# A change to a kernel

A Trainium2 kernel in Tile. Each change is traced through the code before it is run; then its result is given, and at the end why.

## The inputs

From the reference program:

~~~python
kernel_name = 'mk_xattn_seq_d4_seqx_r8_71b4a1'
~~~

The reference program's inputs, by name, type and shape:

~~~text
x: float32 [8, 256, 128]
ctx_512: float32 [8, 64, 64]
mask_BxSxS_ik0: int32 [8, 256, 256]
mask_Bx1xS2_if1: int32 [8, 1, 64]
L0_xattn_Wq: float32 [128, 128]
L0_xattn_Wk: float32 [128, 64]
L0_xattn_Wv: float32 [128, 64]
L0_xattn_Wo: float32 [128, 128]
L0_xattn_gate_w1: float32 [64, 192]
L0_xattn_gate_b1: float32 [64]
L0_xattn_gate_w2: float32 [1, 64]
L0_xattn_gate_b2: float32 [1]
L0_xattn_ent_w: float32 [1, 128]
L0_xattn_ent_b: float32 [1]
L0_xattn_ln_scale: float32 [128]
L0_xattn_ln_bias: float32 [128]
L0_xattn_mem_pos_embed: float32 [1, 64, 128]
L1_xattn_Wq: float32 [128, 128]
L1_xattn_bq: float32 [128]
L1_xattn_Wk: float32 [64, 128]
L1_xattn_bk: float32 [128]
L1_xattn_Wv: float32 [64, 128]
L1_xattn_bv: float32 [128]
L1_xattn_Wo: float32 [128, 128]
L1_xattn_bo: float32 [128]
L2_xattn_norm_g: float32 [128]
L2_xattn_norm_b: float32 [128]
L2_xattn_sa_kv: float32 [6, 128, 2048]
L2_xattn_sa_q: float32 [6, 128, 1024]
L2_xattn_sa_ow: float32 [6, 1024, 128]
L2_xattn_sa_ob: float32 [6, 128]
L2_xattn_ca_kv: float32 [6, 64, 2048]
L2_xattn_ca_q: float32 [6, 128, 1024]
L2_xattn_ca_ow: float32 [6, 1024, 128]
L2_xattn_ca_ob: float32 [6, 128]
L2_xattn_ff_w1: float32 [6, 128, 512]
L2_xattn_ff_b1: float32 [6, 512]
L2_xattn_ff_w2: float32 [6, 512, 128]
L2_xattn_ff_b2: float32 [6, 128]
L2_xattn_pre_g: float32 [6, 128]
L2_xattn_pre_b: float32 [6, 128]
L3_xattn_Wq: float32 [128, 128]
L3_xattn_bq: float32 [128]
L3_xattn_Wk: float32 [64, 128]
L3_xattn_bk: float32 [128]
L3_xattn_Wv: float32 [64, 128]
L3_xattn_bv: float32 [128]
L3_xattn_gamma: float32 [128]
L3_xattn_beta: float32 [128]
~~~

## The kernel

This version passes the check below. Parts that the changes do not touch are left out, as marked.

~~~python
from contextlib import ExitStack
import concourse.bass as bass
import concourse.tile as tile
from concourse import mybir
from concourse.masks import make_identity
from concourse._compat import with_exitstack
F32 = mybir.dt.float32
I32 = mybir.dt.int32
BF16 = mybir.dt.bfloat16
AF = mybir.ActivationFunctionType
ALU = mybir.AluOpType
AX = mybir.AxisListType
PSUM = bass.MemoryType.PSUM
P = 128
B, S, D = 8, 256, 128
M, DM = 64, 64
NL, H, HD, FF = 6, 16, 64, 512
HC = H * HD // P
NT = B * S // P
QT = S // P
BIG = 1.0e30
@with_exitstack
def tile_xattn_stack(ctx: ExitStack, tc: tile.TileContext, io, out: bass.AP):
    nc = tc.nc
    const = ctx.enter_context(tc.tile_pool(name="const", bufs=1))
    wpool = ctx.enter_context(tc.tile_pool(name="wpool", bufs=1))
    act = ctx.enter_context(tc.tile_pool(name="act", bufs=2))
    small = ctx.enter_context(tc.tile_pool(name="small", bufs=4))
    heap = ctx.enter_context(tc.tile_pool(name="heap", bufs=1))
    psum = ctx.enter_context(tc.tile_pool(name="psum", bufs=4, space=PSUM))
    counter = [0]
    def uniq(base):
        counter[0] += 1
        return f"{base}_{counter[0]}"
    def two_banks(base):
        return psum.tile([P, 1024], F32, tag="ps", name=uniq(base))
    def one_bank(base):
        return two_banks(base)[:, :512]
    def tp_tile():
        return one_bank("tp")
    def mm_tile():
        return one_bank("mm")
    def big(tag, bufs=4, shape=(P, 1024), dtype=F32):
        return heap.tile(list(shape), dtype, tag=tag, name=uniq(tag), bufs=bufs)
    def sb(shape, tag, bufs=2, pool=None):
        return (pool or act).tile(shape, F32, tag=tag, name=uniq(tag), bufs=bufs)
    def sm(shape, tag):
        return small.tile(shape, F32, tag=tag, name=uniq(tag))
    def load_const(name, shape):
        t_ = const.tile(shape, F32, tag=name, name=name)
        nc.sync.dma_start(out=t_, in_=io[name])
        return t_
    def bcast_rows(name, parts=P):
        v = io[name]
        t_ = const.tile([parts, v.shape[0]], F32, tag=name, name=name)
        nc.sync.dma_start(out=t_, in_=v.partition_broadcast(parts))
        return t_
    def column(name):
        v = io[name]
        t_ = const.tile([v.shape[0], 1], F32, tag=name, name=name)
        nc.sync.dma_start(out=t_, in_=v.unsqueeze(1))
        return t_
    room = {
        "first": [sb([P, 4096], "eTc", 2, heap), 0],
# ... lines 65 to 68 left out
    def place(where, n, rows=P):
        whole, used = room[where]
        room[where][1] = used + n
        assert used + n <= whole.shape[-1]
        return whole[:rows, used : used + n]
    def load_into(where, name, rows, n, queue=None):
        t_ = place(where, n, rows)
        (queue or nc.sync).dma_start(out=t_, in_=io[name])
        return t_
    def bcast_into(where, name):
        t_ = place(where, D)
        nc.sync.dma_start(out=t_, in_=io[name].partition_broadcast(P))
        return t_
    ident = const.tile([P, P], F32, tag="ident", name="ident")
    make_identity(nc, ident)
    t = const.tile([P, NT, D], F32, tag="t", name="t")
    x_v = io["x"].rearrange("b (j p) d -> p (b j) d", p=P)
    ctx2 = const.tile([P, B, M], F32, tag="ctx2", name="ctx2")
# ... lines 87 to 105 left out
    mask_in = []
    for i, tag in enumerate("kkqq"):
        mask_in.append(big(tag, shape=(P, 2, QT, S), dtype=I32))
        nc.sync.dma_start(out=mask_in[i], in_=mask_v[:, 2 * i : 2 * i + 2])
    ln0_g = column("L0_ln_scale")
# ... lines 111 to 120 left out
    norm_b = column("L2_norm_b")
    pre_g = load_const("L2_pre_gT", [D, NL])
    pre_b = load_const("L2_pre_bT", [D, NL])
    ff_b1 = load_const("L2_ff_b1T", [P, NL, FF // P])
    w3q = load_const("L3_Wq", [D, D])
    w3k = load_const("L3_Wk", [DM, D])
# ... lines 127 to 132 left out
    mhalf = const.tile([P, QT], F32, tag="mhalf", name="mhalf")
    nc.gpsimd.memset(mhalf, -0.5)
    ones = const.tile([B, P], F32, tag="ones", name="ones")
    nc.gpsimd.memset(ones, 1.0)
    tiny = const.tile([B, 1], F32, tag="tiny", name="tiny")
    nc.gpsimd.memset(tiny, 1e-9)
    hmask = const.tile([P, H], F32, tag="hmask", name="hmask")
    nc.gpsimd.memset(hmask, 1.0)
    nc.gpsimd.affine_select(
        out=hmask, in_=hmask, compare_op=ALU.is_ge, fill=0.0, base=0,
        pattern=[[-8, H]], channel_multiplier=1,
    )
    nc.gpsimd.affine_select(
        out=hmask, in_=hmask, compare_op=ALU.is_ge, fill=0.0, base=7,
        pattern=[[8, H]], channel_multiplier=-1,
    )
    hmask8 = const.tile([P, 8], F32, tag="hmask8", name="hmask8")
    for r in range(2):
        rows = slice(64 * r, 64 * r + 64)
        nc.vector.tensor_copy(hmask8[rows], hmask[rows, 8 * r : 8 * r + 8])
    cmask = const.tile([P, 4], F32, tag="cmask", name="cmask")
    nc.gpsimd.memset(cmask, 1.0)
    nc.gpsimd.affine_select(
        out=cmask, in_=cmask, compare_op=ALU.is_ge, fill=0.0, base=0,
        pattern=[[-32, 4]], channel_multiplier=1,
    )
    nc.gpsimd.affine_select(
        out=cmask, in_=cmask, compare_op=ALU.is_ge, fill=0.0, base=31,
        pattern=[[32, 4]], channel_multiplier=-1,
    )
    W = {}
    def load_sa(l):
        sk = sb([D, H * HD], "w_sk", 1, wpool)
        nc.sync.dma_start(out=sk, in_=io["L2_sa_kv"][l][:, : H * HD])
        sv = sb([D, 4, 2, 2 * HD], "w_sv", 1, wpool)
        sv_v = io["L2_sa_kv"][l][:, H * HD :].rearrange("p (g a x) -> p a g x", g=2, a=4)
        for a in range(4):
            nc.sync.dma_start(out=sv[:, a], in_=sv_v[:, a])
        sq = sb([D, H * HD], "w_sq", 1, wpool)
        nc.sync.dma_start(out=sq, in_=io["L2_sa_q"][l])
        sow = sb([P, HC, D], "w_sow", 1, wpool)
        nc.sync.dma_start(out=sow, in_=io["L2_sa_ow"][l].rearrange("(c p) d -> p c d", p=P))
        ob = sb([P, D], "w_sob", 1, wpool)
        nc.sync.dma_start(out=ob, in_=io["L2_sa_ob"][l].partition_broadcast(P))
        W["sa", l] = (sk, sv, sq, sow, ob)
    def load_ca(l):
        ckv = sb([P, H * HD], "w_ckv", 1, wpool)
        for i in range(2):
            nc.sync.dma_start(
                out=ckv[DM * i : DM * i + DM],
                in_=io["L2_ca_kv"][l][:, H * HD * i : H * HD * (i + 1)],
            )
        cq = sb([D, H * HD], "w_cq", 1, wpool)
        nc.sync.dma_start(out=cq, in_=io["L2_ca_q"][l])
        cow = sb([P, HC, D], "w_cow", 1, wpool)
        nc.sync.dma_start(out=cow, in_=io["L2_ca_ow"][l].rearrange("(c p) d -> p c d", p=P))
        ob = sb([P, D], "w_cob", 1, wpool)
        nc.sync.dma_start(out=ob, in_=io["L2_ca_ob"][l].partition_broadcast(P))
        W["ca", l] = (ckv, cq, cow, ob)
    def load_ff(l):
        w1 = sb([D, FF], "w_f1", 1, wpool)
        nc.sync.dma_start(out=w1, in_=io["L2_ff_w1"][l])
        w2 = sb([P, FF // P, D], "w_f2", 1, wpool)
        nc.sync.dma_start(out=w2, in_=io["L2_ff_w2"][l].rearrange("(c p) d -> p c d", p=P))
        ob = sb([P, D], "w_fb", 1, wpool)
        nc.sync.dma_start(out=ob, in_=io["L2_ff_b2"][l].partition_broadcast(P))
        W["ff", l] = (w1, w2, ob)
    dram = ctx.enter_context(tc.tile_pool(name="dram", bufs=1, space=bass.MemoryType.DRAM))
    mask_d = dram.tile([B, S, S], BF16, tag="mask_d", name="mask_d")
    mask_dv = mask_d.rearrange("b (x q) k -> b q x k", q=32)
    def load_mask(b):
        nm = act.tile([P, S // 32, S], BF16, tag="nm", name=uniq("nm"), bufs=2)
        for a in range(4):
            nc.sync.dma_start(out=nm[32 * a : 32 * a + 32], in_=mask_dv[b])
        return nm
    nm2 = const.tile([P, B, M], BF16, tag="nm2", name="nm2")
    nc.vector.memset(nm2, 0.0)
    ones0 = const.tile([P, 32], BF16, tag="ones0", name="ones0")
    nc.vector.memset(ones0, 0.0)
    nc.vector.memset(ones0[0:1], 1.0)
    def stats(xin, eps):
        st = sm([P, QT, 6], "st")
        mv = sm([P, QT, 2], "mv")
        for j in range(QT):
            nc.vector.bn_stats(st[:, j, :], xin[:, j, :])
            nc.vector.bn_aggr(mv[:, j, :], st[:, j, :])
        ve = sm([P, QT], "ve")
        nc.gpsimd.tensor_scalar(ve, mv[:, :, 1], eps, None, ALU.add)
        rstd = sm([P, QT], "rstd")
        nc.gpsimd.tensor_tensor(rstd, ve, mhalf, ALU.pow)
        return mv, rstd
    def tt(b):
        return t[:, QT * b : QT * (b + 1), :]
    plan = {}
    def at(tick, phase, fn):
        plan.setdefault(tick, []).append((phase, fn))
    def copy_to(out_, in_, on_vector=False):
        if on_vector:
            nc.vector.tensor_copy(out_, in_)
        else:
            nc.scalar.copy(out_, in_)
    def residual(b, bias):
        tb = sb([P, QT, D], "tb", 3)
        nc.gpsimd.tensor_tensor(
            tb, tt(b), bias.unsqueeze(1).to_broadcast([P, QT, D]), ALU.add
        )
        return tb
    def values_of(b, wvo):
        ps = two_banks("mm").rearrange("p (r k x) -> p r k x", r=2, k=2)
# ... lines 242 to 251 left out
        vw = big("v", shape=(P, 2, 2, 2, D))
        nc.scalar.copy(
            vw.rearrange("p r k g d -> p (r k g d)"), ps.rearrange("p r k x -> p (r k x)")
        )
        return vw
    def plan_weights_64(tick, qt, qT, keys, values, mask, take):
        tl = {}
        def scores():
            sc = two_banks("sc").rearrange("p (q x) -> p q x", q=4)
            if mask is None:
                for i in range(4):
                    for a in range(4):
# ... lines 264 to 273 left out
                        )
                tl["sc"] = sc.rearrange("p q x -> p (q x)")
                return
            for q in range(4):
# ... lines 278 to 285 left out
                for a in range(4):
# ... lines 287 to 289 left out
                    )
            tl["sc"] = sc.rearrange("p q x -> p (q x)")
        def lower():
            sc = tl.pop("sc")
            e = big("e", shape=(P, 16, M))
            nc.scalar.copy(e.rearrange("p h k -> p (h k)"), sc)
            m = sm([P, 16], "m16")
            nc.vector.tensor_reduce(m, sc.rearrange("p (h k) -> p h k", k=M), AX.X, ALU.max)
            nc.gpsimd.tensor_tensor(
                e, e, m.unsqueeze(2).to_broadcast([P, 16, M]), ALU.subtract
            )
            tl["e"] = e
        def exps():
            nc.scalar.activation(tl["e"], tl["e"], AF.Exp)
        def divide():
            r = sm([P, 16], "r16")
            nc.vector.tensor_reduce(r, tl["e"], AX.X, ALU.add)
            nc.vector.reciprocal(r, r)
            nc.gpsimd.tensor_tensor(
                tl["e"], tl["e"], r.unsqueeze(2).to_broadcast([P, 16, M]), ALU.mult
            )
        def turn():
            e = tl.pop("e").rearrange("p (q h) (k x) -> p (h k) q x", q=4, x=32)
            eT = big("k" if mask is None else "o", shape=(P, 8, 4, 32))
            for i in range(2):
                nc.vector.transpose(eT[:, 4 * i : 4 * i + 4], e[:, 4 * i : 4 * i + 4])
            tl["eT"] = eT
        def sums_by_head():
            ps = mm_tile()
            eT, vw = tl.pop("eT"), values()
            for k in range(2):
                for j in range(4):
                    nc.tensor.matmul(
                        ps[32 * j : 32 * j + 32, :P], lhsT=vw[:, 4 * k + j, :],
                        rhs=eT[:, 2 * j + k].rearrange("p q x -> p (q x)"),
                        start=(k == 0), stop=(k == 1),
                    )
            tl["oT"] = sb([P, P], "o0", 3)
            nc.scalar.copy(tl["oT"], ps[:, :P])
        def outputs():
            ps = mm_tile()
            nc.tensor.matmul(
                ps[:, :D], lhsT=tl.pop("oT"), rhs=S0["wo"], start=True, stop=True
            )
            take(ps)
        def sums():
            ps = mm_tile()
            eT, vw = tl.pop("eT"), values()
            for s in range(8):
                g, r, k = s // 4, s // 2 % 2, s % 2
                nc.tensor.matmul(
                    ps[:, :D], lhsT=eT[:, s].rearrange("p q x -> p (q x)"),
                    rhs=vw[:, r, k, g, :], start=(s == 0), stop=(s == 7),
                )
            take(ps)
        at(tick, 1, scores)
        at(tick, 2, lower)
        at(tick + 1, 2.4, divide)
        at(tick + 2, 2.5, turn)
        if mask is None:
            at(tick + 1, 2.05, exps)
            at(tick + 3, 3.0, sums_by_head)
            at(tick + 3, 4.6, outputs)
        else:
            at(tick, 8, exps)
            at(tick + 3, 3.0, sums)
    S0 = {}
    def keys(w, out_, bias=None):
        ps = mm_tile()
        nc.tensor.matmul(
            ps, lhsT=w, rhs=ctx_all.rearrange("p b m -> p (b m)"), start=True, stop=True
        )
        if bias is None:
            nc.vector.tensor_tensor(
                out_, ps.rearrange("p (b m) -> p b m", b=B),
                posT.unsqueeze(1).to_broadcast([D, B, M]), ALU.add,
            )
        else:
            nc.vector.tensor_scalar(
                out_, ps.rearrange("p (b m) -> p b m", b=B), bias, None, ALU.add
            )
    def small_keys(where, w, bias=None):
        out_ = place(where, B * M).rearrange("p (b m) -> p b m", b=B)
        keys(w, out_, bias)
        return out_
    xT = place("first", B * S)
    gate = const.tile([P, NT], F32, tag="gate", name="gate")
    flag = const.tile([P, B], F32, tag="flag", name="flag")
    nflag = const.tile([P, B], F32, tag="nflag", name="nflag")
    cg = const.tile([64, B], F32, tag="cg", name="cg")
    def turn_x(c):
        ps = tp_tile()
        for j in range(4):
            nc.tensor.transpose(ps[:, j * P : (j + 1) * P], t[:, 4 * c + j, :], ident)
        copy_to(xT[:, c * 512 : (c + 1) * 512], ps, c % 2 == 0)
    def keys_l0():
        S0["k0T"] = small_keys("second", w0k)
    def logits():
        esel = place("second", B * B).rearrange("p (a b) -> p a b", a=B)
        nc.vector.memset(esel, 0.0)
        for b in range(B):
            nc.vector.tensor_copy(esel[:, b, b : b + 1], entw)
        lg_ps = mm_tile()
        for b in range(B):
            nc.tensor.matmul(
                lg_ps[:B, :S], lhsT=esel[:, b, :], rhs=xT[:, b * S : (b + 1) * S],
                start=(b == 0), stop=(b == B - 1),
            )
        S0["lg"] = [big("e")]
        lg, aw, law = (S0["lg"][0][:B, i * S : (i + 1) * S] for i in range(3))
        nc.vector.tensor_scalar(lg, lg_ps[:B, :S], entb, None, ALU.add)
        lmax = sm([B, 1], "lmax")
        nc.vector.tensor_reduce(lmax, lg, AX.X, ALU.max, negate=True)
        lsum = sm([B, 1], "lsum")
        nc.scalar.activation(aw, lg, AF.Exp, bias=lmax, accum_out=lsum)
        nc.vector.reciprocal(lsum, lsum)
        nc.vector.tensor_scalar(aw, aw, lsum, None, ALU.mult)
        S0["lg"] += [aw, law]
    def entropy():
        _, aw, law = S0.pop("lg")
        nc.scalar.activation(law, aw, AF.Ln, bias=tiny)
        nc.vector.tensor_mul(law, law, aw)
        nent = sm([B, 1], "lmax")
        nc.vector.tensor_reduce(nent, law, AX.X, ALU.add)
        read = sm([B, 1], "read")
        nc.vector.tensor_scalar(read, nent, -1.0, None, ALU.is_lt)
        S0["rdiag"] = sm([B, B], "rdiag")
        nc.vector.tensor_scalar(S0["rdiag"], ident[:B, :B], read, None, ALU.mult)
    def pool_context():
        S0["pooled"] = sm([DM, B], "pooled")
        nc.vector.tensor_reduce(S0["pooled"], ctx_all, AX.X, ALU.add)
        nc.vector.tensor_scalar(S0["pooled"], S0["pooled"], 1.0 / M, None, ALU.mult)
    def gate_context():
        cg_ps = mm_tile()
        nc.tensor.matmul(cg_ps[:64, :B], lhsT=w1b, rhs=S0["pooled"], start=True, stop=True)
        nc.vector.tensor_scalar(cg, cg_ps[:64, :B], b1g, None, ALU.add)
    def gate_inputs():
        S0["h"] = []
        for half in range(2):
            ps = two_banks("mm")
            for i in range(2):
                c = 2 * half + i
                nc.tensor.matmul(
                    ps[:64, i * 512 : (i + 1) * 512], lhsT=w1a,
                    rhs=xT[:, c * 512 : (c + 1) * 512], start=True, stop=True,
                )
            S0["h"].append(ps)
    def gate_hidden():
        S0["hs"] = [big("k"), big("k")]
        for b in range(B):
            h = S0["hs"][b // 4][:64, (b % 4) * S : (b % 4 + 1) * S]
            ps = S0["h"][b // 4][:64, (b % 4) * S : (b % 4 + 1) * S]
            nc.scalar.activation(h, ps, AF.Sigmoid, bias=cg[:, b : b + 1])
            nc.vector.scalar_tensor_tensor(h, ps, cg[:, b : b + 1], h, ALU.add, ALU.mult)
    def gates():
        ps = mm_tile()
        for n in range(NT):
            nc.tensor.matmul(
                ps[:, n : n + 1], lhsT=S0["hs"][n // 8][:64, (n % 8) * P : (n % 8 + 1) * P],
                rhs=w2g, start=True, stop=True,
            )
        nc.scalar.activation(gate, ps[:, :NT], AF.Sigmoid, bias=b2g)
    def flags():
        ps = mm_tile()
        nc.tensor.matmul(ps[:, :B], lhsT=ones, rhs=S0["rdiag"], start=True, stop=True)
        nc.vector.tensor_copy(flag, ps[:, :B])
        nc.vector.tensor_scalar(nflag, flag, -1.0, 1.0, ALU.mult, ALU.add)
    def turn_outputs():
        perm = place("first", P)
        nc.gpsimd.tensor_copy(
            perm.rearrange("p (j a f) -> p j a f", j=4, a=4),
            ident.rearrange("p (a j f) -> p j a f", j=4, a=4),
        )
        ps = mm_tile()
        nc.tensor.matmul(ps[:, :D], lhsT=perm, rhs=w0o, start=True, stop=True)
        S0["wo"] = place("first", D)
        nc.vector.tensor_copy(S0["wo"], ps[:, :D])
    def fold_l1():
        scale = float(D) ** -0.5
        k1T = S0["k1T"] = small_keys("third", w1k, b1k)
        tps = tp_tile()
        nc.tensor.transpose(tps[:, :P], w1q, ident)
        wqT = place("second", P)
        nc.scalar.mul(wqT, tps[:, :P], scale)
        S0["wqT"] = wqT
    def fold_l1_keys():
        scale = float(D) ** -0.5
        k1T, wqT = S0["k1T"], S0["wqT"]
        ps = mm_tile()
        nc.tensor.matmul(
            ps, lhsT=wqT, rhs=k1T.rearrange("p b m -> p (b m)"), start=True, stop=True
        )
        S0["K1q"] = place("third", B * M).rearrange("p (b m) -> p b m", b=B)
        nc.scalar.copy(S0["K1q"].rearrange("p b m -> p (b m)"), ps)
        S0["bqb"] = place("fourth", P)
        nc.vector.tensor_scalar(S0["bqb"], b1q.to_broadcast([P, P]), scale, None, ALU.mult)
    def fold_l1_values():
        tps = tp_tile()
        nc.tensor.transpose(tps[:, :DM], w1v, ident[:DM, :DM])
        wvT = place("second", DM)
        nc.scalar.copy(wvT, tps[:, :DM])
        bvb = place("second", P)
        nc.vector.tensor_copy(bvb, b1v.to_broadcast([P, P]))
        S0["wvT"], S0["bvb"] = wvT, bvb
    def fold_l1_outputs():
        wvT, bvb = S0["wvT"], S0["bvb"]
        ps = two_banks("mm")
        nc.tensor.matmul(ps[:DM, :D], lhsT=wvT, rhs=w1o, start=True, stop=True)
        nc.tensor.matmul(ps[:, 512 : 512 + D], lhsT=bvb, rhs=w1o, start=True, stop=True)
        wvo = place("second", D)
        bvo = place("second", D)
        nc.scalar.copy(wvo[:DM], ps[:DM, :D])
        nc.scalar.copy(bvo, ps[:, 512 : 512 + D])
        S0["wvo1"], S0["bvo"] = wvo, bvo
    def values_l1():
        ps = two_banks("mm")
        for j in range(QT):
            for b in range(B):
# ... lines 508 to 510 left out
                )
        S0["VW1"] = sb([P, B, D], "AT", 1, heap)
        nc.vector.tensor_tensor(
            S0["VW1"], ps.rearrange("p (b d) -> p b d", b=B),
            S0["bvo"].unsqueeze(1).to_broadcast([P, B, D]), ALU.add,
        )
    def mask_keys():
        mi = big("q", dtype=I32)
        mi = mi[0:1, : B * M].rearrange("p (b m) -> p b m", b=B)
        nc.sync.dma_start(out=mi, in_=io["mask_Bx1xS2_if1"].rearrange("b o m -> o b m"))
        nc.vector.tensor_scalar(nm2[0:1], mi, 0.0, -BIG, ALU.is_equal, ALU.mult)
    mask_bf = []
    def mask(i):
        if i % 2 == 0:
            mask_bf.append(big("v", shape=(P, 4, QT, S), dtype=BF16))
        nc.vector.tensor_scalar(
            mask_bf[i // 2][:, 2 * (i % 2) : 2 * (i % 2) + 2], mask_in[i], 0.0, -BIG,
            ALU.is_equal, ALU.mult,
        )
    def store_masks():
        for i in range(2):
            nc.sync.dma_start(
                out=mask_d[4 * i : 4 * i + 4].rearrange("b (h p) k -> p b h k", p=P),
                in_=mask_bf[i],
            )
    def plan_start():
        at(-4, 0, lambda: turn_x(0))
        at(-4, 1, keys_l0)
        at(-4, 2, pool_context)
        for c in range(1, 4):
            at(0, 3.1 + 0.1 * c, lambda c=c: turn_x(c))
        at(0, 3.6, gate_context)
        at(1, 3.0, gate_inputs)
        at(1, 3.1, gate_hidden)
        at(1, 3.2, turn_outputs)
        for i in range(4):
            at(1, 8.5, lambda i=i: mask(i))
        at(1, 8.6, store_masks)
        at(2, 3.4, gates)
        at(2, 3.6, logits)
        at(3, 4, entropy)
        at(3, 4.1, fold_l1)
        at(4, 4, flags)
        at(4, 4.1, fold_l1_keys)
        at(5, 4, fold_l1_values)
        at(6, 4, fold_l1_outputs)
        at(7, 4, values_l1)
        at(16, 6, mask_keys)
    def plan_l0(b, T):
        st = {}
        def queries():
            ps = mm_tile()
            nc.tensor.matmul(
                ps[:, :S], lhsT=w0q, rhs=xT[:, b * S : (b + 1) * S], start=True, stop=True
            )
            st["q"] = sb([P, QT, D], "xn", 3).rearrange("p a d -> p (a d)")
            nc.scalar.mul(st["q"], ps[:, :S], 8.0 ** -0.5)
        def spread_keys():
            st["k"] = big("q", shape=(D, 8, M))
            nc.gpsimd.tensor_tensor(
                st["k"], S0["k0T"][:, b].unsqueeze(1).to_broadcast([D, 8, M]),
                hmask8.unsqueeze(2).to_broadcast([D, 8, M]), ALU.mult,
            )
        def make_values():
            ps = mm_tile()[:, : 2 * 32].rearrange("p (k x) -> p k x", k=2)
            for k in range(2):
                for a in range(4):
# ... lines 578 to 581 left out
                    )
            st["VW"] = big("v")[:, :256].rearrange("p (s x) -> p s x", x=32)
            nc.vector.tensor_tensor(
                st["VW"].rearrange("p s (a f) -> p s a f", a=4),
                ps.rearrange("p k (j f) -> p (k j) f", j=4).unsqueeze(2).to_broadcast(
                    [P, 8, 4, 8]
                ),
                cmask.unsqueeze(1).unsqueeze(3).to_broadcast([P, 8, 4, 8]), ALU.mult,
            )
        def add(qt, ps):
            if qt == 0:
                st["y"] = sb([P, QT, D], "y")
            n = QT * b + qt
            nc.vector.scalar_tensor_tensor(
                st["y"][:, qt, :], ps[:, :D], gate[:, n : n + 1], t[:, n, :], ALU.mult, ALU.add
            )
        def moments():
            mv, rstd = stats(st["y"], 1e-5)
            nm = sm([P, QT], "nm")
            nc.gpsimd.tensor_tensor(nm, mv[:, :, 0], rstd, ALU.mult)
            st["nm"], st["rstd"] = sm([P, QT], "nm0"), rstd
            nc.gpsimd.tensor_scalar(st["nm"], nm, -1.0, None, ALU.mult)
        def normal():
            y = st["y"]
            for j in range(QT):
                nc.scalar.activation(
                    y[:, j, :], y[:, j, :], AF.Identity, scale=st["rstd"][:, j : j + 1],
                    bias=st["nm"][:, j : j + 1],
                )
            st["kept"] = sb([P, QT, D], "tb", 3)
            nc.scalar.mul(st["kept"], tt(b), nflag[:, b : b + 1])
        def scaled():
            ps = tp_tile()
            y = st.pop("y")
            for j in range(QT):
                nc.tensor.transpose(ps[:, j * P : (j + 1) * P], y[:, j, :], ident)
            st["yT"] = sb([D, S], "tT", 5)
            nc.scalar.activation(st["yT"], ps[:, :S], AF.Identity, scale=ln0_g, bias=ln0_b)
        def mix():
            ps = tp_tile()
            yT = st.pop("yT")
            for j in range(QT):
                nc.tensor.transpose(
                    ps[:, j * P : (j + 1) * P], yT[:, j * P : (j + 1) * P], ident
                )
            nc.vector.scalar_tensor_tensor(
                tt(b), ps[:, :S].rearrange("p (a d) -> p a d", a=QT), flag[:, b : b + 1],
                st.pop("kept"), ALU.mult, ALU.add,
            )
        at(T - 2, 3.3, queries)
        at(T - 2, 7, spread_keys)
        at(T + 2, 3.2, make_values)
        for qt in range(QT):
            plan_weights_64(
                T + qt, qt, lambda: st["q"], lambda: st["k"], lambda: st["VW"], None,
                lambda ps, qt=qt: add(qt, ps),
            )
        at(T + 4, 6, moments)
        at(T + 5, 2.95, normal)
        at(T + 5, 4.8, scaled)
        at(T + 6, 4.7, mix)
    def plan_l1(b, T):
        st = {}
        def trans():
            ps = tp_tile()
            for j in range(QT):
                nc.tensor.transpose(ps[:, j * P : (j + 1) * P], tt(b)[:, j, :], ident)
            st["tT"] = sb([D, S], "tT", 5)
            nc.scalar.copy(st["tT"], ps[:, :S])
            st["tb"] = residual(b, b1o)
        def weights():
            sc = mm_tile()
            for j in range(QT):
                nc.tensor.matmul(
                    sc[:, j * M : (j + 1) * M], lhsT=st["tT"][:, j * P : (j + 1) * P],
                    rhs=S0["K1q"][:, b, :], start=True, stop=False,
                )
                nc.tensor.matmul(
                    sc[:, j * M : (j + 1) * M], lhsT=S0["bqb"], rhs=S0["k1T"][:, b, :],
                    start=False, stop=True,
                )
            nm = sm([P, QT], "nm1")
            nc.vector.tensor_reduce(
                nm, sc[:, :P].rearrange("p (j k) -> p j k", j=QT), AX.X, ALU.max, negate=True
            )
            st["e"] = sb([P, P], "e1")
            st["r"] = sm([P, QT], "r1")
            for j in range(QT):
                nc.scalar.activation(
                    st["e"][:, j * M : (j + 1) * M], sc[:, j * M : (j + 1) * M], AF.Exp,
                    bias=nm[:, j : j + 1], accum_out=st["r"][:, j : j + 1],
                )
        def turn():
            nc.vector.reciprocal(st["r"], st["r"])
            tps = tp_tile()
            nc.tensor.transpose(tps[:, :P], st.pop("e"), ident)
            st["eT"] = sb([P, P], "o0", 3)
            nc.scalar.copy(st["eT"], tps[:, :P])
        def values():
            ps = two_banks("mm").rearrange("p (j x) -> p j x", j=QT)
            eT = st.pop("eT")
            for j in range(QT):
                rows = slice(j * M, (j + 1) * M)
                nc.tensor.matmul(
                    ps[:, j, :D], lhsT=eT[rows, :], rhs=S0["VW1"][rows, b, :],
                    start=True, stop=True,
                )
            for j in range(QT):
                nc.vector.scalar_tensor_tensor(
                    t[:, QT * b + j, :], ps[:, j, :D], st["r"][:, j : j + 1], st["tb"][:, j, :],
                    ALU.mult, ALU.add,
                )
        for n, step in enumerate((trans, weights, turn, values)):
            at(T + n, 4.5 - 0.1 * n, step)
    def ahead(b, stats_at, normal_at, tT_at, g, bias, st, on_scalar=True):
        def moments():
            st["mv"] = sm([P, QT, 2], "mv")
            for j in range(QT):
                six = sm([P, 6], "six")
                nc.vector.bn_stats(six, tt(b)[:, j, :])
                nc.vector.bn_aggr(st["mv"][:, j, :], six)
        def scales():
            mv = st["mv"]
            ve = sm([P, QT], "ve")
            nc.gpsimd.tensor_scalar(ve, mv[:, :, 1], 1e-5, None, ALU.add)
            st["rstd"] = sm([P, QT], "rstd")
            nc.gpsimd.tensor_tensor(st["rstd"], ve, mhalf, ALU.pow)
            if on_scalar:
                nm = sm([P, QT], "nm")
                nc.gpsimd.tensor_tensor(nm, mv[:, :, 0], st["rstd"], ALU.mult)
                st["nm"] = sm([P, QT], "nm2")
                nc.gpsimd.tensor_scalar(st["nm"], nm, -1.0, None, ALU.mult)
        def normal():
            st["xn"] = sb([P, QT, D], "xn", 3)
            for j in range(QT):
                if on_scalar:
                    nc.scalar.activation(
                        st["xn"][:, j, :], tt(b)[:, j, :], AF.Identity,
                        scale=st["rstd"][:, j : j + 1], bias=st["nm"][:, j : j + 1],
                    )
                else:
                    nc.vector.tensor_scalar(
                        st["xn"][:, j, :], tt(b)[:, j, :], st["mv"][:, j, 0:1],
                        st["rstd"][:, j : j + 1], ALU.subtract, ALU.mult,
                    )
        def trans():
            ps = tp_tile()
            xn = st.pop("xn")
            for j in range(QT):
                nc.tensor.transpose(ps[:, j * P : (j + 1) * P], xn[:, j, :], ident)
            st["tT"] = sb([D, S], "tT", 5)
            nc.scalar.activation(st["tT"], ps[:, :S], AF.Identity, scale=g, bias=bias)
        at(*stats_at, moments)
        at(stats_at[0], 8.4, scales)
        at(*normal_at, normal)
        at(*tT_at, trans)
    def plan_sa(l, b, T):
        st = {"q": [], "k": [], "v": [], "oT": [], "eT": []}
        def project(w, tag, scale, c4, on_vector):
            res = big(tag, shape=(P, HC // 2, S))
            ps = two_banks("mm")
# ... lines 743 to 754 left out
        def project_v(half_):
# ... lines 756 to 767 left out
            st["v"].append(res)
        def plan_weights(tick, second, g, jj):
            tl = {}
            def scores():
# ... lines 772 to 783 left out
            def exps():
# ... lines 785 to 798 left out
                tl["e"], tl["rs"] = e, rs
            def divide():
                e, rs = tl["e"], tl["rs"]
                nc.vector.reciprocal(rs, rs)
                for i in range(4):
                    nc.gpsimd.tensor_scalar(
                        e[:, i, :], e[:, i, :], rs[:, i : i + 1], 1.0, ALU.mult, ALU.mult
                    )
            def turn():
                e = tl.pop("e")
                if len(st["eT"]) <= g:
                    st["eT"].append(sb([P, 2, 8, 8, 32], "eTc", 2, heap))
                eT = st["eT"][g]
                for r in range(2):
                    nc.vector.transpose(
                        eT[:, r, :, 2 * jj : 2 * jj + 2, :],
                        e[:, 2 * r : 2 * r + 2, :].rearrange("p j (k x) -> p k j x", x=32),
                    )
# ... lines 817 to 819 left out
            at(tick + second, 2.2 if second else 8.1, turn)
        def values(g):
            ops = [two_banks("mm").rearrange("p (a x) -> p a x", a=2) for _ in range(2)]
            for kb in range(8):
                for a in range(4):
                    for r in range(2):
                        rows = slice(32 * a, 32 * a + 32)
                        nc.tensor.matmul(
                            ops[a // 2][r * HD : (r + 1) * HD, a % 2, :S],
                            lhsT=st["v"][kb // 4][
                                rows, kb % 4, (2 * g + r) * HD : (2 * g + r + 1) * HD
                            ],
                            rhs=st["eT"][g][rows, r, kb].rearrange("p a x -> p (a x)"),
                            start=(kb == 0), stop=(kb == 7),
                        )
            oT = big("o", shape=(P, HC // 2, S))
            st["oT"].append(oT)
            for i in range(2):
                copy_to(oT[:, 2 * i : 2 * i + 2, :], ops[i][:, :, :S], i == 0)
        def out_proj():
            sow = W["sa", l][3]
            st["ps"] = mm_tile()
            for j in range(QT):
                for c in range(HC):
                    nc.tensor.matmul(
                        st["ps"][:, j * D : (j + 1) * D],
                        lhsT=st["oT"][c // 4][:, c % 4, j * P : (j + 1) * P],
                        rhs=sow[:, c, :], start=(c == 0), stop=(c == HC - 1),
                    )
        def add_out():
            nc.vector.tensor_add(
                tt(b), st.pop("ps")[:, :S].rearrange("p (a d) -> p a d", a=QT), st["tb"]
            )
        def res():
            st["tb"] = residual(b, W["sa", l][4])
        def mask():
            st["nm"] = load_mask(b)
# ... lines 857 to 872 left out
    def plan_ca_weights(l, T):
        st = {}
        W["fold", l] = st
        def turned(i):
            w = W["ca", l][i]
            z = big("o", shape=(P, 4, HC, 32))
            nc.vector.transpose(z, w.rearrange("p (c j x) -> p j c x", j=4, x=32))
            zd = dram.tile([4, 32, 4, HC * 32], F32, tag="wd", name=uniq("wd"), bufs=2)
            for j in range(4):
                nc.sync.dma_start(
                    out=zd[j].rearrange("b i x -> i b x"),
                    in_=z[:, j].rearrange("p c x -> p (c x)"),
                )
            W["cab", l, i] = zd
        def fetched(i):
            w = W["ca", l][i]
            nc.sync.dma_start(out=w, in_=W.pop(("cab", l, i)).rearrange("j b i x -> (j b) (i x)"))
            st[i] = w.rearrange("p (i c x) -> p i c x", i=4, x=32)
        def regrouped():
            st["kvT"] = big("o", shape=(P, HC, 4, 32))
            nc.gpsimd.tensor_copy(st["kvT"].rearrange("p c i x -> p i c x"), st[0])
        def folded(name, part, w, scale=None):
            def fn():
                tiles = [two_banks("mm").rearrange("p (c d) -> p c d", c=HC) for _ in range(2)]
                res = sb([P, HC, D], name, 1, heap)
                for c in range(HC):
                    for r in range(2):
# ... lines 900 to 907 left out
                for r in range(2):
                    rows = slice(r * HD, (r + 1) * HD)
                    if scale is None:
                        nc.scalar.copy(res[rows], tiles[r][rows])
                    else:
                        nc.scalar.mul(res[rows], tiles[r][rows], scale)
                st[name] = res
# ... lines 915 to 918 left out
        at(T + 1, 8.05, regrouped)
        at(T + 2, 3.6, folded("AT", 0, lambda c: st[1][:, :, c, :], HD ** -0.5))
        at(T + 3, 3.6, folded("WVO", 1, lambda c: W["ca", l][2][:, c, :]))
    keys_of = {}
    def plan_ca(l, b, T):
        st = {}
        fold = W["fold", l]
        def keys_both():
            res = [big("q", shape=(D, 4, 4, M)) for _ in range(2)]
            for g in range(2):
                ps = two_banks("mm").rearrange("p (r a x) -> p r a x", r=2, a=4)
                for a in range(4):
                    for r in range(2):
                        rows = slice(r * DM, (r + 1) * DM)
                        nc.tensor.matmul(
                            ps[:, r, a, :], lhsT=fold["AT"][rows, 4 * g + a, :],
                            rhs=ctx2[rows, b : b + 2, :].rearrange("p b m -> p (b m)"),
                            start=True, stop=True,
                        )
                for i in range(2):
                    nc.scalar.copy(
                        res[i][:, :, 2 * g : 2 * g + 2, :].rearrange("p a r k -> p r a k"),
                        ps[:, :, :, i * M : (i + 1) * M],
                    )
            keys_of[b], keys_of[b + 1] = res
        def make_values():
            st["VW"] = values_of(b, fold["WVO"])
        def res():
            st["tb"] = residual(b, W["ca", l][3])
        ahead(b, (T - 4, 6), (T - 3, 2.95), (T - 2, 2.9), norm_g, norm_b, st)
        if b % 2 == 0:
            at(T - 2, 3.7, keys_both)
        at(T + 2, 3.2, make_values)
        at(T + 2, 7, res)
        def add(qt, ps):
            nc.vector.tensor_add(t[:, QT * b + qt, :], ps[:, :D], st["tb"][:, qt, :])
        for qt in range(QT):
            plan_weights_64(
                T + qt, qt, lambda: st["tT"], lambda: keys_of[b], lambda: st["VW"],
                nm2[:, b].unsqueeze(1).to_broadcast([P, 4, M]), lambda ps, qt=qt: add(qt, ps),
            )
    def plan_ff(l, b, T, T_second):
        st = {}
        def first():
            w1 = W["ff", l][0]
            hT = big("o", shape=(P, FF // P, S))
            ps = two_banks("mm")
            for c in range(FF // P):
                nc.tensor.matmul(
                    ps[:, c * S : (c + 1) * S], lhsT=w1[:, c * P : (c + 1) * P], rhs=st["tT"],
                    start=True, stop=True,
                )
            for c in range(FF // P):
                nc.scalar.activation(
                    hT[:, c, :], ps[:, c * S : (c + 1) * S], AF.Relu, bias=ff_b1[:, l, c : c + 1]
                )
            st["hT"] = hT
            st["tb"] = residual(b, W["ff", l][2])
        def second():
            w2 = W["ff", l][1]
            ps = mm_tile()
            hT = st.pop("hT")
            for j in range(QT):
                for c in range(FF // P):
                    nc.tensor.matmul(
                        ps[:, j * D : (j + 1) * D], lhsT=hT[:, c, j * P : (j + 1) * P],
                        rhs=w2[:, c, :], start=(c == 0), stop=(c == FF // P - 1),
                    )
            nc.vector.tensor_add(
                tt(b), ps[:, :S].rearrange("p (a d) -> p a d", a=QT), st["tb"]
            )
        ahead(b, (T - 3, 6), (T - 2, 3.3), (T - 1, 2.9), pre_g[:, l : l + 1], pre_b[:, l : l + 1], st)
        at(T, 3.1, first)
        at(T_second, 3.2, second)
    out_v = out.rearrange("b (j p) d -> b p j d", p=P)
    def plan_l3(b, T):
        st = {}
        def trans():
            ps = tp_tile()
            for j in range(QT):
                nc.tensor.transpose(ps[:, j * P : (j + 1) * P], tt(b)[:, j, :], ident)
            st["tT"] = sb([D, S], "tT", 5)
            nc.scalar.copy(st["tT"], ps[:, :S])
        def project():
            ps = mm_tile()
            nc.tensor.matmul(ps[:, :S], lhsT=w3q, rhs=st.pop("tT"), start=True, stop=True)
            nc.tensor.matmul(
                ps[:M, S : S + D], lhsT=ctx2[:DM, b], rhs=w3v, start=True, stop=True
            )
            st["q"] = sb([D, S], "q1")
            nc.vector.tensor_scalar(
                st["q"], ps[:, :S], b3q, float(D) ** -0.5, ALU.add, ALU.mult
            )
            st["v"] = sb([M, D], "v1")
            nc.vector.tensor_add(st["v"], ps[:M, S : S + D], b3v)
        def weights():
            sc = mm_tile()
            nc.tensor.matmul(sc[:M, :S], lhsT=S0["k3T"][:, b], rhs=st.pop("q"), start=True, stop=True)
            nm = sm([M, 1], "nm3")
            nc.vector.tensor_reduce(nm, sc[:M, :S], AX.X, ALU.max, negate=True)
            st["e"] = sb([M, S], "tT", 5)
            st["rs"] = sm([M, 1], "rs3")
            nc.scalar.activation(st["e"], sc[:M, :S], AF.Exp, bias=nm, accum_out=st["rs"])
        def values():
            v, rs = st.pop("v"), st.pop("rs")
            nc.vector.reciprocal(rs, rs)
            nc.vector.tensor_scalar(v, v, rs, None, ALU.mult)
            ps = mm_tile()
            for j in range(QT):
                nc.tensor.matmul(
                    ps[:, j * D : (j + 1) * D], lhsT=st["e"][:, j * P : (j + 1) * P], rhs=v,
                    start=True, stop=True,
                )
            y = st["y"] = sb([P, QT, D], "y")
            nc.vector.tensor_add(y, ps[:, :S].rearrange("p (a d) -> p a d", a=QT), tt(b))
            st["norm"] = stats(y, 1e-6)
        def finish():
            y, (mv, rstd) = st.pop("y"), st.pop("norm")
            for j in range(QT):
                nc.vector.tensor_scalar(
                    y[:, j, :], y[:, j, :], mv[:, j, 0:1], rstd[:, j : j + 1],
                    ALU.subtract, ALU.mult,
                )
            nc.gpsimd.tensor_tensor(y, y, ln3_g.unsqueeze(1).to_broadcast([P, QT, D]), ALU.mult)
            nc.gpsimd.tensor_tensor(y, y, ln3_b.unsqueeze(1).to_broadcast([P, QT, D]), ALU.add)
            nc.sync.dma_start(out=out_v[b], in_=y)
        for n, step in enumerate((trans, project, weights, values, finish)):
            at(T + n, 4.5 - 0.1 * n, step)
    at(0, -1, lambda: load_sa(0))
    at(8, -1, lambda: load_ca(0))
    at(8, -0.9, lambda: load_ff(0))
    plan_start()
    for b in range(B):
        plan_l0(b, 2 * b)
        plan_l1(b, 2 * b + 7)
    T0 = 2 * B + 1
    for l in range(NL):
        T_ca = T0 + 4 * B
        T_next = T_ca + 2 * B
        for b in range(B):
            plan_sa(l, b, T0 + 4 * b)
        plan_ca_weights(l, T_ca - 6)
        for b in range(B):
            plan_ca(l, b, T_ca + 2 * b)
            T_ff = T_ca + 2 * b + 7
            plan_ff(l, b, T_ff, T_ff + (2 if l + 1 < NL else 1))
        if l > 0:
            at(T0 + 8, -1, lambda l=l: load_ff(l))
        if l + 1 < NL:
            at(T_ca + 4, -1, lambda l=l: load_sa(l + 1))
            at(T_next + 1, -1, lambda l=l: load_ca(l + 1))
        T0 = T_next
    def keys_l3():
        S0["k3T"] = sb([D, B, M], "AT", 1, heap)
        keys(w3k, S0["k3T"], b3k)
    at(T_ca + 11, 3.9, keys_l3)
    for b in range(B):
        plan_l3(b, T_ca + 2 * b + 9)
    engines = (
        mybir.EngineType.PE, mybir.EngineType.DVE, mybir.EngineType.Activation,
        mybir.EngineType.Pool,
    )
    order = mybir.DependencyInfo(mybir.DependencyClass.NoSync, mybir.DependencyReason.DATA)
    last = {}
    for tick in sorted(plan):
        for _, fn in sorted(plan[tick], key=lambda item: item[0]):
            traced = nc.cur_bb.bb.instructions
            start = len(traced)
            fn()
            for ins in nc.cur_bb.bb.instructions[start:]:
                if ins.engine not in engines:
                    continue
                if ins.engine in last:
                    tc.add_manual_dep(ins, last[ins.engine].name, order, reason="plan")
                last[ins.engine] = ins
def _layout(x):
    import numpy as np
    def T(a):
        return np.ascontiguousarray(np.asarray(a).T)
    a = {
# ... lines 1099 to 1112 left out
        "L2_pre_bT": T(x["L2_xattn_pre_b"]),
        "L2_ff_b1T": np.transpose(np.reshape(x["L2_xattn_ff_b1"], (NL, FF // P, P)), (2, 0, 1)),
    }
    for name in ("gate_b1", "gate_b2", "ent_b", "ln_scale", "ln_bias"):
# ... lines 1117 to 1125 left out
def kernel(**inputs):
    import concourse.bacc as _bacc
    import concourse.tile as _tile
    from concourse import mybir as _mybir
    from concourse.bass_utils import run_bass_kernel_spmd as _run
    nc = _bacc.Bacc("TRN2", target_bir_lowering=False, num_devices=1)
    arrays, io = {}, {}
    for name, a in _layout(inputs).items():
        arrays[f"in_{name}_dram"] = a
        io[name] = nc.dram_tensor(
            f"in_{name}_dram", a.shape, _mybir.dt.from_np(a.dtype), kind="ExternalInput"
        ).ap()
    out = nc.dram_tensor("out_0_dram", (B, S, D), F32, kind="ExternalOutput").ap()
# ... lines 1139 to 1143 left out
~~~

## The check

Each version is built for the chip and then run in the instruction-level simulator with its race detector on. The run must end, and the outputs must be finite and agree with the reference within bounds. A version can fail by a data race, a semaphore race, a deadlock, NaN or inf, wrong values, a read of memory that it has not written, or a refusal by the build. The simulator fills memory that was never written with NaN and refuses most reads of bytes that still belong to an earlier tile. Tile gives a tile its slot at its first write; tiles of one tag take their slots in the order in which the code first writes them, while other ready work may be reordered; a deadlock over slots is found when the kernel is built.

## Change 1, to the kernel above

~~~diff
--- before.py
+++ after.py
@@ -160,6 +160,8 @@
         out=cmask, in_=cmask, compare_op=ALU.is_ge, fill=0.0, base=31,
         pattern=[[32, 4]], channel_multiplier=-1,
     )
+    cones = const.tile([P, 4, 8], F32, tag="cones", name="cones")
+    nc.gpsimd.tensor_copy(cones, cmask.unsqueeze(2).to_broadcast([P, 4, 8]))
     W = {}
     def load_sa(l):
         sk = sb([D, H * HD], "w_sk", 1, wpool)
@@ -315,17 +317,22 @@
                 nc.vector.transpose(eT[:, 4 * i : 4 * i + 4], e[:, 4 * i : 4 * i + 4])
             tl["eT"] = eT
         def sums_by_head():
-            ps = mm_tile()
+            ps = two_banks("mm").rearrange("p (i x) -> p i x", i=2)
             eT, vw = tl.pop("eT"), values()
-            for k in range(2):
-                for j in range(4):
-                    nc.tensor.matmul(
-                        ps[32 * j : 32 * j + 32, :P], lhsT=vw[:, 4 * k + j, :],
-                        rhs=eT[:, 2 * j + k].rearrange("p q x -> p (q x)"),
-                        start=(k == 0), stop=(k == 1),
-                    )
+            for i in range(2):
+                for k in range(2):
+                    for j in range(4):
+                        nc.tensor.matmul(
+                            ps[32 * j : 32 * j + 32, i, :P],
+                            lhsT=cones.rearrange("p a f -> p (a f)") if i == 0
+                            else vw[:, 4 * k + j, :],
+                            rhs=eT[:, 2 * j + k].rearrange("p q x -> p (q x)"),
+                            start=(k == 0), stop=(k == 1),
+                        )
+            r = sb([P, P], "r0", 2)
+            nc.vector.reciprocal(r, ps[:, 0, :P])
             tl["oT"] = sb([P, P], "o0", 3)
-            nc.scalar.copy(tl["oT"], ps[:, :P])
+            nc.vector.tensor_tensor(tl["oT"], ps[:, 1, :P], r, ALU.mult)
         def outputs():
             ps = mm_tile()
             nc.tensor.matmul(
@@ -344,14 +351,15 @@
             take(ps)
         at(tick, 1, scores)
         at(tick, 2, lower)
-        at(tick + 1, 2.4, divide)
-        at(tick + 2, 2.5, turn)
         if mask is None:
             at(tick + 1, 2.05, exps)
-            at(tick + 3, 3.0, sums_by_head)
-            at(tick + 3, 4.6, outputs)
+            at(tick + 1, 2.5, turn)
+            at(tick + 2, 3.0, sums_by_head)
+            at(tick + 2, 4.6, outputs)
         else:
             at(tick, 8, exps)
+            at(tick + 1, 2.4, divide)
+            at(tick + 2, 2.5, turn)
             at(tick + 3, 3.0, sums)
     S0 = {}
     def keys(w, out_, bias=None):
@@ -435,7 +443,7 @@
                 )
             S0["h"].append(ps)
     def gate_hidden():
-        S0["hs"] = [big("k"), big("k")]
+        S0["hs"] = [big("o"), big("o")]
         for b in range(B):
             h = S0["hs"][b // 4][:64, (b % 4) * S : (b % 4 + 1) * S]
             ps = S0["h"][b // 4][:64, (b % 4) * S : (b % 4 + 1) * S]
@@ -555,7 +563,7 @@
         at(5, 4, fold_l1_values)
         at(6, 4, fold_l1_outputs)
         at(7, 4, values_l1)
-        at(16, 6, mask_keys)
+        at(15, 6, mask_keys)
     def plan_l0(b, T):
         st = {}
         def queries():
@@ -608,6 +616,7 @@
                     y[:, j, :], y[:, j, :], AF.Identity, scale=st["rstd"][:, j : j + 1],
                     bias=st["nm"][:, j : j + 1],
                 )
+        def keep():
             st["kept"] = sb([P, QT, D], "tb", 3)
             nc.scalar.mul(st["kept"], tt(b), nflag[:, b : b + 1])
         def scaled():
@@ -630,16 +639,17 @@
             )
         at(T - 2, 3.3, queries)
         at(T - 2, 7, spread_keys)
-        at(T + 2, 3.2, make_values)
+        at(T + 1, 3.2, make_values)
         for qt in range(QT):
             plan_weights_64(
                 T + qt, qt, lambda: st["q"], lambda: st["k"], lambda: st["VW"], None,
                 lambda ps, qt=qt: add(qt, ps),
             )
-        at(T + 4, 6, moments)
-        at(T + 5, 2.95, normal)
-        at(T + 5, 4.8, scaled)
-        at(T + 6, 4.7, mix)
+        at(T + 3, 6, moments)
+        at(T + 4, 2.95, normal)
+        at(T + 4, 4.9, keep)
+        at(T + 4, 4.8, scaled)
+        at(T + 5, 4.7, mix)
     def plan_l1(b, T):
         st = {}
         def trans():
@@ -957,7 +967,7 @@
                 T + qt, qt, lambda: st["tT"], lambda: keys_of[b], lambda: st["VW"],
                 nm2[:, b].unsqueeze(1).to_broadcast([P, 4, M]), lambda ps, qt=qt: add(qt, ps),
             )
-    def plan_ff(l, b, T, T_second):
+    def plan_ff(l, b, T, T_second, steps=None):
         st = {}
         def first():
             w1 = W["ff", l][0]
@@ -987,8 +997,9 @@
             nc.vector.tensor_add(
                 tt(b), ps[:, :S].rearrange("p (a d) -> p a d", a=QT), st["tb"]
             )
-        ahead(b, (T - 3, 6), (T - 2, 3.3), (T - 1, 2.9), pre_g[:, l : l + 1], pre_b[:, l : l + 1], st)
-        at(T, 3.1, first)
+        first_at, *steps = steps or (3.1, (T - 3, 6), (T - 2, 3.3), (T - 1, 2.9))
+        ahead(b, *steps, pre_g[:, l : l + 1], pre_b[:, l : l + 1], st)
+        at(T, first_at, first)
         at(T_second, 3.2, second)
     out_v = out.rearrange("b (j p) d -> b p j d", p=P)
     def plan_l3(b, T):
@@ -1019,10 +1030,12 @@
             st["e"] = sb([M, S], "tT", 5)
             st["rs"] = sm([M, 1], "rs3")
             nc.scalar.activation(st["e"], sc[:M, :S], AF.Exp, bias=nm, accum_out=st["rs"])
+        def divide():
+            rs = st.pop("rs")
+            nc.vector.reciprocal(rs, rs)
+            nc.vector.tensor_scalar(st["v"], st["v"], rs, None, ALU.mult)
         def values():
-            v, rs = st.pop("v"), st.pop("rs")
-            nc.vector.reciprocal(rs, rs)
-            nc.vector.tensor_scalar(v, v, rs, None, ALU.mult)
+            v = st.pop("v")
             ps = mm_tile()
             for j in range(QT):
                 nc.tensor.matmul(
@@ -1042,16 +1055,21 @@
             nc.gpsimd.tensor_tensor(y, y, ln3_g.unsqueeze(1).to_broadcast([P, QT, D]), ALU.mult)
             nc.gpsimd.tensor_tensor(y, y, ln3_b.unsqueeze(1).to_broadcast([P, QT, D]), ALU.add)
             nc.sync.dma_start(out=out_v[b], in_=y)
-        for n, step in enumerate((trans, project, weights, values, finish)):
-            at(T + n, 4.5 - 0.1 * n, step)
+        at(T, 0.5, trans)
+        at(T, 4.5, project)
+        at(T + 1, 4.3, weights)
+        at(T + 1, 8.6, divide)
+        at(T + 2, 4.2, values)
+        at(T + 3, 4.1, finish)
     at(0, -1, lambda: load_sa(0))
     at(8, -1, lambda: load_ca(0))
     at(8, -0.9, lambda: load_ff(0))
     plan_start()
     for b in range(B):
         plan_l0(b, 2 * b)
-        plan_l1(b, 2 * b + 7)
-    T0 = 2 * B + 1
+        plan_l1(b, 2 * b + 6)
+    T0 = 2 * B
+    T_end = {}
     for l in range(NL):
         T_ca = T0 + 4 * B
         T_next = T_ca + 2 * B
@@ -1061,7 +1079,18 @@
         for b in range(B):
             plan_ca(l, b, T_ca + 2 * b)
             T_ff = T_ca + 2 * b + 7
-            plan_ff(l, b, T_ff, T_ff + (2 if l + 1 < NL else 1))
+            if l + 1 < NL:
+                plan_ff(l, b, T_ff, T_ff + 2)
+            elif b < B - 2:
+                plan_ff(l, b, T_ff, T_ff + 1)
+            else:
+                T_ff -= b - B + 3
+                done = T_ca + 2 * b + 4
+                plan_ff(
+                    l, b, T_ff, T_ff + 1,
+                    (4.6, (done, 6), (done, 8.7), (T_ff, 2.9)),
+                )
+            T_end[b] = T_ff + 1
         if l > 0:
             at(T0 + 8, -1, lambda l=l: load_ff(l))
         if l + 1 < NL:
@@ -1069,11 +1098,11 @@
             at(T_next + 1, -1, lambda l=l: load_ca(l + 1))
         T0 = T_next
     def keys_l3():
-        S0["k3T"] = sb([D, B, M], "AT", 1, heap)
+        S0["k3T"] = big("k", shape=(D, B, 2 * M))[:, :, :M]
         keys(w3k, S0["k3T"], b3k)
-    at(T_ca + 11, 3.9, keys_l3)
+    at(T_ca + 6, 3.9, keys_l3)
     for b in range(B):
-        plan_l3(b, T_ca + 2 * b + 9)
+        plan_l3(b, T_end[b] + 1)
     engines = (
         mybir.EngineType.PE, mybir.EngineType.DVE, mybir.EngineType.Activation,
         mybir.EngineType.Pool,
~~~

### Trace

1. The diff in order.
- `cones`: new const tile [P,4,8], 128 B per partition, a GpSimd copy of `cmask`.
- `sums_by_head`: two banks instead of one, 16 matmuls instead of 8, new act tag "r0" (2 x 512 B), normalisation after the matmuls.
- `plan_weights_64`: without a mask, no `divide`; `turn`, `sums_by_head` and `outputs` come one tick earlier.
- `gate_hidden`: tag "o" instead of "k". `mask_keys`: tick 15.
- `plan_l0`: steps from `make_values` on one tick earlier; `kept` moves to `keep` at (T+4, 4.9).
- `plan_ff`: optional `steps`. `plan_l3`: new ticks, `divide` split out.
- Driver: L1 at 2b+6, `T0 = 2 * B`, `T_end`; the last layer's b=6 and b=7 get their own FF ticks; `k3T` moves from "AT" to a "k" slot at T_ca+6.

2. Does the deferred division give the same softmax? `e` is viewed as "p (q h) (k x) -> p (h k) q x"; the 32x32 block transpose gives eT[32a+x, 2h+k, q, r] = e[32a+r, 4q+h, 32k+x]. With j = h, `cones` has 1 at row p, column (a,f), exactly where p//32 == a. Row 32j+8a+f of `ps[:, 0]` is therefore the sum over x and k for group a and head j, at column (q,r). `vw` is masked by the same `cmask`, so row (a,f) of `ps[:, 1]` is the numerator of the same group. Each output row is divided by its own sum. The maximum was subtracted over the same 64 keys, so each sum is at least about 1 and the reciprocal is finite.

3. Do the start flags clash? Bank 0 holds i=0, bank 1 holds i=1. In each bank, j = 0..3 write quadrants 0..3; k=0 starts and k=1 adds. The Trainium skill's PSUM page puts the clearing of written bits at bank x quadrants written, so j=1's start leaves quadrant 0 alone, and i=1's start is in another bank. Every one of the 128 rows and 128 columns read is written.

4. Are the new operands legal? `nc.vector.reciprocal(r, ps[:, 0, :P])` has one PSUM input, and `tensor_tensor(tl["oT"], ps[:, 1, :P], r, ALU.mult)` one PSUM and one SBUF input; VectorE may have one from PSUM. The GpSimd copy is SBUF to SBUF. `cones` flattens to 32 contiguous columns, the same width as `vw[:, 4 * k + j, :]`. The PSUM tag "ps" still takes one two-bank slot per call, as `one_bank` already did. Space grows by 1,152 B; the total cannot be formed from the printed lines.

5. Do values exist when L0 reads them? For b=0, T=0: exps (1, 2.05), turn (1, 2.5), `make_values` (1, 3.2), `sums_by_head` (2, 3.0). `S0["wo"]` comes at (1, 3.2), `outputs` at (2, 4.6). `add` reads `gate`, written at (2, 3.4). The second half adds at (3, 4.6), moments follow at (3, 6), normal at (4, 2.95). `keep` reads `nflag`, written by `flags` at (4, 4); at (4, 4.9) that is later, whereas the old place beside `normal` would have been too early. `mix` at (5, 4.7) reads `flag` and `kept`. L1 `trans` is at (6, 4.5). `K1q` (4, 4.1) precedes `weights` at (7, 4.4), and `VW1` (7, 4) precedes `values` at (9, 4.2).

6. Could tag "tb" (3 slots) jam? `kept` of b lives from 2b+4 at 4.9 to 2b+5 at 4.7; the L1 `tb` from 2b+6 at 4.5 to 2b+9 at 4.2. At (8, 4.9) the live tiles are L1's b=0 and b=1 and `kept` of b=2: three. By (10, 4.5) b=0 is gone, and at (10, 4.9) there are again three. Strict rotation would hand `kept` of b=2 the slot of L1's b=0, still live; Tile takes slots from a free pool, and `kept` of b=1 freed one at tick 7. At the L0 end, the three-tile stretch (18, 4.9) to (19, 4.2) is inside the old stretch moved one tick, as `T0` moved. SA's own allocation ticks are left out.

7. Other L0 tags.
- "k": `mask_in` holds two, eT of ticks 0 and 1 take the rest, and the third eT at (3, 2.5) follows `mask(0)` at (1, 8.5). With `hs` on "o", nothing more presses on "k" at these ticks.
- "o": `hs` takes two of four, read last by `gates` at (2, 3.4).
- "q": at (15, 6) b=7's keys were last read by scores at (15, 1), so `mi` has room.
- "y": allocated T+2, released by `scaled` at (T+4, 4.8); the next begins at (T+4, 4.6), so two live, two slots.
- "eTc": `wo` is last read at (17, 4.6) with T0=16, formerly (18, 4.6) with 17; the offset is equal.

8. The last FF steps, relative to T_ca. b=6: T_ff = 19-1 = 18, done = 16; CA's second `sums` is at (16, 3.0), moments (16, 6), scales (16, 8.4), normal (16, 8.7), transpose (18, 2.9), first (18, 4.6), second (19, 3.2). b=7: T_ff = 21-2 = 19, done = 18, second at 20. `first_at, *steps` leaves three pairs for `ahead`, in the order that it names.

9. L3. `T_end[b]+1` gives 9, 11, .., 19 for b=0..5, then 20 and 21. `trans` at (T, 0.5) follows the FF second at T-1. b=0 `weights` at (10, 4.3) reads `k3T`, written at (6, 3.9); its slice [:, :, :M] gets all of [D,B,M]. L0's "k" tiles are long released; SA's use is in left-out lines. `divide` at T+1 reads `v` from T and `rs` from T+1; `values` pops `v` only.

10. L3 slots at the tight end. "v1": b=5 is allocated (19, 4.5), b=6 (20, 4.5), b=7 (21, 4.5); b=5 is read last at (21, 4.2), so two suffice. "q1": b=5 is read at (20, 4.3), b=7 wants it at (21, 4.5). "y": b=5 finishes at (22, 4.1), b=7 begins at (23, 4.2).

11. "tT" has 5 slots. At (11, 0.5) there live CA b=5 (until scores at (11, 1)), CA b=6, FF b=2, L3's e of b=0 (until (11, 4.2)) and the new L3 b=1: five. The next claim is at (12, 2.9), after three were released. It fits exactly, again by the free pool. The end ticks 18 to 21 hold fewer, as CA's last scores are at 15.

12. Weighing. No certain fault was found. The riskiest points are "tb" at (8, 4.9) and "tT" at (11, 0.5), both full to the slot. Liveness counts of three and five close them, given slots taken from a free pool; were that not so, a deadlock at build would come first. The riskiest new access is `gate` at (2, 4.6), closed by `at(2, 3.4, gates)`. The forecast is a pass, with deadlock as the main alternative.

Verdict before the run: it passes the check (chance of passing: 82 in 100).

### Result

The version passed the check. It also gave the right result on a Trainium2 chip.

## Why change 1 passed

A near version deadlocked:

~~~text
DeadlockException: Deadlock detected!
Tile k_37_300 (needed by I-309, InstActivation from kernel.py::450) is waiting for a slot of tag 'k' of pool 'heap' (bufs=4); all of that tag's slots are held by k_33_290, k_36_299, k_5_107, k_6_109.
Tile mm_47_366 (needed by I-367, InstMatmult from kernel.py::325) is waiting for a slot of tag 'ps' of pool 'psum' (bufs=4); all of that tag's slots are held by mm_35_296, mm_38_318, mm_39_321, sc_43_340.
Tile w_sk_970_6405 (needed by I-6406, InstDMACopy from kernel.py::168) is waiting for a slot of tag 'w_sk' of pool 'wpool' (bufs=1); all of that tag's slots are held by w_sk_15_205.
[cut]
~~~

From that version to this one:

~~~diff
--- before.py
+++ after.py
@@ -444,5 +444,5 @@
             S0["h"].append(ps)
     def gate_hidden():
-        S0["hs"] = [big("k"), big("k")]
+        S0["hs"] = [big("o"), big("o")]
         for b in range(B):
             h = S0["hs"][b // 4][:64, (b % 4) * S : (b % 4 + 1) * S]
@@ -617,4 +617,5 @@
                     bias=st["nm"][:, j : j + 1],
                 )
+        def keep():
             st["kept"] = sb([P, QT, D], "tb", 3)
             nc.scalar.mul(st["kept"], tt(b), nflag[:, b : b + 1])
@@ -647,4 +648,5 @@
         at(T + 3, 6, moments)
         at(T + 4, 2.95, normal)
+        at(T + 4, 4.9, keep)
         at(T + 4, 4.8, scaled)
         at(T + 5, 4.7, mix)
~~~

The deciding place is tag "k" (four slots) at tick 1. Two slots hold the `mask_in` tiles until `mask(i)` at (1, 8.5). `turn` now runs at `tick + 1`, so the first eT takes a third at (1, 2.5). `S0["hs"] = [big("o"), big("o")]` keeps `gate_hidden` at (1, 3.1) off that tag.

The near version had `big("k")` there: 2 + 1 + 2 = 5 claims. Its message names k_5 and k_6 (likely the masks), k_33 (likely the eT) and k_36 (likely `hs[0]`) as holders; the activation that waits is likely `gate_hidden`'s on `hs[1]`. The masks could be freed only by `mask`, which `add_manual_dep` keeps behind `gate_hidden` on the vector engine. The eT could be freed only by `sums_by_head`, likely the matmul that lacks an mm_47 slot while mm_35, likely the second tile of `gate_inputs`, waits for `gate_hidden`.

The kernel before the change had `hs` on "k" safely because `at(tick + 2, 2.5, turn)` put the first eT after `gate_hidden`: two masks and two hidden tiles fill four slots.

The rule, from code and message: claims that the planned order puts before the first release must fit the slots when the releasing steps are kept behind the waiting one.

The trace in hindsight. The forecast was right. Step 7 decided it, with "With `hs` on "o", nothing more presses on "k"", but in one line, without counting the five claims of the alternative; step 12 instead ranked "tb" and "tT" as riskiest. False: step 11, "after three were released": by (12, 2.9) four are gone, CA b=5, FF b=2, L3's e of b=0, and L3 b=1's tile, popped by `project` at (11, 4.5). Steps 6 and 9 leave SA's use of "tb" and "k" to left-out lines, step 7 finds room on "q" without a word on SA's use of it, step 4 leaves the space total open, and steps 6 and 11 lean on the free pool; the clean build settles these for this version.

To carry over. When a step is moved earlier in a fixed per-engine order, count for its tag every tile claimed before the first planned release, including tiles that other steps borrow from that tag, and check that the releasing step is not queued behind the waiting one.
